# A change to a kernel

A Trainium2 kernel in raw Bass. Each change is traced through the code before it is run; then its result is given, and at the end why.

## The inputs

From the reference program:

~~~python
kernel_name = 'mk_xattn_ffn_d1_seqx_r4_8d4906'
~~~

The reference program's inputs, by name, type and shape:

~~~text
x: float32 [4, 1024, 256]
ctx_1024: float32 [4, 154, 256]
L0_xattn_Wk: float32 [256, 256]
L0_xattn_Wv: float32 [256, 256]
L0_xattn_bv: float32 [256]
L0_xattn_Wq: float32 [256, 256]
L0_xattn_bq: float32 [256]
L0_xattn_Wo: float32 [256, 256]
L0_xattn_bo: float32 [256]
L0_ffn_shared_w1: float32 [1024, 256]
L0_ffn_shared_w2: float32 [256, 1024]
L0_ffn_experts_w1: float32 [8, 1024, 256]
L0_ffn_experts_w2: float32 [8, 256, 1024]
L0_ffn_gate_w: float32 [8, 256]
~~~

## The kernel

This version passes the check below. Parts that the changes do not touch are left out, as marked.

~~~python
from contextlib import ExitStack
import concourse.bass as bass
from concourse import mybir
F32 = mybir.dt.float32
F16 = mybir.dt.float16
BF16 = mybir.dt.bfloat16
I32 = mybir.dt.int32
U32 = mybir.dt.uint32
ALU = mybir.AluOpType
ACT = mybir.ActivationFunctionType
AX = mybir.AxisListType
SUM = bass.bass_isa.ReduceOp.add
P = 128
def xattn_moe_kernel(nc, x, ctx_in, Wk, Wv, bv, Wq, bq, Wo, bo, sw1, sw2, ew1, ew2, gate_w, out):
    B, S, D = x.shape
    C = ctx_in.shape[1]
    E, HID, _ = ew1.shape
    KD = D // P
    KH = HID // P
    C2 = C - P
    NT = B * S // P
    JT = S // P
    R = 2 * P
    SHARED = B * S // R
    ROUTED = (2 * B * S + E * (R - 1)) // R
    SH1 = 9
    SH2 = SHARED - SH1
    NF = SHARED + ROUTED
    HALVES = 2 * ROUTED
    BANKS = HID * R // P // 512
    CB = KH // BANKS
    NS = E + 1
    SLOT = 4 * KD * HID
    EPS = 1e-5
    ROW_SCALE_LOG = 11
    ROW_SCALE = float(1 << ROW_SCALE_LOG)
    NEG_SCALE = -float(D) ** -0.5
# ... lines 38 to 43 stand in the diff
    sb_list = ExitStack()
    with sb_list as es:
        def sb(name, shape, dt):
# ... lines 47 to 49 left out
        rows_dram = nc.dram_tensor("ln_rows", [NT * P, 2 * D], F16, kind="Internal").ap()
# ... lines 51 to 54 left out
        work = sb("work", [P, 5120], F32)
# ... lines 56 to 79 left out
        tab = sb("tab", [P, 3, NF], F32)
        woff = sb("woff", [P, NF], I32)
        tok = sb("tok", [P, HALVES], U32)
        idx = sb("idx", [P, 2], U32)
        slot_u = sb("slot_u", [P, 2, NT], U32)
        gates = sb("gates", [P, 2, NT], F32)
        wflat = wts[:, :, :].rearrange("p s n -> p (s n)")
        NSL = NS - 1
        att = wts[:, NSL, :].bitcast(F32)
# ... lines 89 to 111 left out
        xn = work[:, 0:512].rearrange("p (u d) -> p u d", u=2)
        xnT = work[:, 512:1024].rearrange("p (u k t) -> p u k t", u=2, k=2)
        sc = work[:, 1024:1024 + 2 * C].rearrange("p (u c) -> p u c", u=2)
# ... lines 115 to 121 stand in the diff
                    t[:, 1024:2048].bitcast(F16).rearrange("p (u d) -> p u d", u=4))
        ln_beside = ln_buffers(work[:, 1920:3968])
# ... lines 124 to 132 stand in the diff
        def by_token(t):
            return t.rearrange("p (i e) -> p i e", e=E)
# ... lines 135 to 137 left out
        m1, m2, sel1, sel2, ex, den = (nt32[:, i, :] for i in range(6))
# ... lines 139 to 143 left out
        RC = 16
        CHUNKS = 2 * NT // RC
# ... lines 146 to 150 left out
        tkf = rout[:, 1280:1280 + 2 * HALVES]
# ... lines 152 to 157 left out
        ps = [es.enter_context(nc.psum_tensor(f"bank{i}", [P, 512], F32)) for i in range(8)]
# ... lines 159 to 163 left out
        pY, pT16 = ps[4], ps[5][:, :].bitcast(F16).rearrange("p (s k t) -> p s k t", s=2, k=2)
        pPre, pTot, pTok = ps[6], ps[7], ps[6]
        names = """x0 x1 x2 x3 w_in c_in b_in const_ready ones_ready u_ready bv_bc u_bc su_pe su_ev values_ready dchain
# ... lines 167 to 173 stand in the diff
        raw_in = [sm["raw_in0"], sm["raw_in1"]]
        rows_st = [sm[f"rows{i}"] for i in range(4)]
        grow_in = [sm[f"grow_in{i}"] for i in range(4)]
        block = es.enter_context(nc.Block())
        def alone(eng):
            eng.sem_inc(sm["passed"], 1)
# ... lines 180 to 185 stand in the diff
        def w1_part(slot_off, s, k, lo, n):
            at = slot_off + (s * KD + k) * HID + lo
            return wflat[:, bass.ds(at, n)]
        def w2_part(slot_off, s, c):
            at = slot_off + 2 * KD * HID + (s * KH + c) * D
            return wflat[:, bass.ds(at, D)]
        def tile_pairs(eng, lo, hi, body):
            if lo % 2 and lo < hi:
                body(lo, 1)
                lo += 1
            pairs = (hi - lo) // 2
            if pairs > 1:
                with eng.Fori(lo // 2, lo // 2 + pairs) as t:
                    body(2 * t, 0)
                    body(2 * t + 1, 1)
                lo += 2 * pairs
            while lo < hi:
                body(lo, lo % 2)
                lo += 1
        @block.sync
        def _(sp):
# ... lines 207 to 219 left out
            def load_w1(t, src):
                if not isinstance(t, int) or t > 0:
                    sp.wait_ge(sm["wt_ps"], 8 * t - 4)
                sp.dma_start(raws[0].rearrange("p (c d) -> p c d", c=KH), src).then_inc(raw_in[0], 16)
            def load_w2(t, src):
                if not isinstance(t, int) or t > 0:
                    sp.wait_ge(sm["wt_ps"], 8 * t)
                sp.dma_start(raws[1].rearrange("p (a h) -> p a h", a=KD), src).then_inc(raw_in[1], 16)
            load_w1(0, sw1.rearrange("(c p) d -> p c d", p=P))
            load_w2(0, sw2.rearrange("(a p) h -> p a h", p=P))
            def load_expert_w1(t):
                load_w1(t, ew1[bass.ds(t - 1, 1)].rearrange("a (c p) d -> p (a c) d", p=P))
            def load_expert_w2(t):
                load_w2(t, ew2[bass.ds(t - 1, 1)].rearrange("a (q p) h -> p (a q) h", p=P))
            def store_rows(z, w, zrow):
                sp.wait_ge(sm["z_lo"], AHEAD + z + 1)
# ... lines 236 to 252 stand in the diff
                sp.wait_ge(sm["y_done"], j + SH1 + 1)
                sp.dma_start(y_dram[bass.ds(j * R, R), :].rearrange("(h p) d -> p h d", p=P),
                             ybuf.rearrange("p (h d) -> p h d", h=2)).then_inc(sm["y_store"], 16)
            tile_pairs(sp, 0, ROUTED, store_y)
            for i in range(0, NT, 2):
                sp.wait_ge(sm["comb_done"], i + 2)
                if i // 2 >= SH1:
                    sp.wait_ge(sm["y_done"], ROUTED + i // 2 + 1)
# ... lines 261 to 263 left out
            sp.wait_ge(sm["out_st"], 16 * NT // 2)
        @block.gpsimd
        def _(pool):
            n = [0]
            def link(ins):
                n[0] += 1
                ins.then_inc(sm["pchain"], 1)
                pool.wait_ge(sm["pchain"], n[0])
# ... lines 272 to 290 left out
            def across(t, m):
                pool.wait_ge(sm["raw_sq"], 4 * t + 2 * m + 2)
                if not isinstance(t, int) or t > 0:
                    pool.wait_ge(sm["scale_ready"], 2 * t + m - 1)
                alone(pool)
                pool.partition_all_reduce(asq[:, m, :], psq[:, m, :], P, SUM)\
                    .then_inc(sm["all_sq"], 1)
            def low(z, w):
                pool.wait_ge(sm["z_hi"], z + 1)
                zf, _, zrow = ln_beside
# ... lines 301 to 314 stand in the diff
                pool.wait_ge(sm["xg_t"], tau)
                alone(pool)
                pool.dma_start(xg[:, :, :], rows_dram[bass.ds(i * R, R), :].rearrange("(h p) d -> p h d", p=P))\
                    .then_inc(sm["rows_in"], 32)
            def rows_by_slot(j, u):
                pool.wait_ge(sm["xg_t"], j + SH1)
                alone(pool)
                pool.tensor_copy(idx[:, :], tok[:, bass.ds(2 * j, 2)]).then_inc(sm["idx_ready"], 1)
                pool.wait_ge(sm["idx_ready"], j + 1)
                alone(pool)
                for h in range(2):
# ... lines 326 to 337 stand in the diff
                if i >= 4:
                    pool.wait_ge(sm["comb_done"], i - 3)
# ... lines 340 to 356 left out
        def _(pe):
# ... lines 358 to 360 left out
            def bank_read(step):
                batch, part = divmod(step - 9, 3)
# ... lines 363 to 460 left out
            def values(i, u, b):
                pe.wait_ge(sm["ptt_done"], 2 * i + 2)
                if not isinstance(i, int) or i > 0:
                    pe.wait_ge(sm["x2_done"], i)
                pe.matmul(pPV[:, 0:D], pT[:, u, 0, :], vct[:, bass.ds(b, 1), 0, :].rearrange("p a d -> p (a d)"),
                          start=True, stop=False)
                pe.matmul(pPV[:, 0:D], pT[0:C2, u, 1, :],
                          vct[0:C2, bass.ds(b, 1), 1, :].rearrange("p a d -> p (a d)"),
                          start=False, stop=True).then_inc(sm["pv_ps"], 1)
            def weight_bank(t, g):
# ... lines 471 to 476 left out
                for r in range(4):
                    if m == 0:
                        k, c = g // 2, (g % 2) * 4 + r
                        src = raws[0][:, c * D + k * P:c * D + (k + 1) * P]
                    else:
                        c, a = 2 * (g - 4) + r // 2, r % 2
                        src = raws[1][:, a * HID + c * P:a * HID + (c + 1) * P]
# ... lines 484 to 486 left out
            def step(i, t, s, b1, b3, beside=lambda place: None):
# ... lines 488 to 502 left out
            def transpose_z(z, w, bufs):
                pe.wait_ge(sm["z_done"], z + 1)
                for k in range(KD):
                    last = pe.transpose(pZT[:, k * P:(k + 1) * P],
                                        bufs[0][:, w % 2, k * P:(k + 1) * P], identf[:, :])
                last.then_inc(sm["zt_ps"], 1)
            def logits(z, w, bufs):
                pe.wait_ge(sm["ztt_done"], AHEAD + z + 1)
                for k in range(KD):
                    last = pe.matmul(pLG[:, bass.ds(z * E, E)], bufs[1][:, w % 2, k, :], gateT[:, k, :],
                                     start=(k == 0), stop=(k == 1))
# ... lines 514 to 537 stand in the diff
                    pe.wait_ge(sm["xt_done"], tau)
                if isinstance(tau, int) and tau == 1:
                    pe.wait_ge(sm["wlo"], 8 * NS)
                for h in range(2):
                    for s in range(2):
                        for k in range(KD):
                            last = pe.transpose(pT16[:, s, k, h * P:(h + 1) * P],
                                                xg[:, h, s * D + k * P:s * D + (k + 1) * P], ident16[:, :])
                last.then_inc(sm["xg_t"], 1)
            def up(tau, u, g, off):
                n = BANKS * tau + g
                if g == 0:
                    pe.wait_ge(sm["xt_done"], tau + 1)
                if not isinstance(tau, int) or tau > 0:
                    pe.wait_ge(sm["silu_done"], n - BANKS + 1)
                for r in range(CB):
                    c = g * CB + r
                    first = True
# ... lines 556 to 562 stand in the diff
                pe.wait_ge(sm["lo_done"], BANKS * tau + g + 1)
                if g == 0 and (not isinstance(tau, int) or tau > 0):
                    pe.wait_ge(sm["y_done"], tau)
                for r in range(CB):
                    c = g * CB + r
                    for sw, sh in ((0, 0), (0, 1), (1, 0)):
                        for h in range(2):
                            first = g == 0 and r == 0 and sw == 0 and sh == 0
                            last = pe.matmul(
                                pY[:, h * D:(h + 1) * D],
                                hring[:, g, sh, r * R + h * P:r * R + (h + 1) * P],
                                w2_part(off, sw, c), start=first and h == 0,
                                stop=(g == BANKS - 1 and r == CB - 1 and sw == 1), skip_group_check=True)
                last.then_inc(sm["y_ps"], 1)
            def offset(tau):
# ... lines 578 to 590 stand in the diff
                    down(tau - 1, 3, old)
                if more:
# ... lines 593 to 599 left out
            def fixed(tau):
# ... lines 601 to 607 left out
            def invert(c):
                pe.wait_ge(sm["oneh_ready"], c + 1)
                for q in range(RC):
                    for h in range(2):
                        last = pe.matmul(pTok[:, h * HALVES:(h + 1) * HALVES], oh_pos[:, q, :],
                                         oh_row[h][:, q, :], start=(c == 0 and q == 0 and h == 0),
                                         stop=(c == CHUNKS - 1 and q == RC - 1), skip_group_check=True)
                last.then_inc(sm["tok_ps"], 1)
# ... lines 616 to 629 stand in the diff
                        logits(z - 1, (z - 1) % 4, ln_last)
                    if z < NT:
                        transpose_z(z, z % 4, ln_last)
            ffn(0, 0, fixed, None, beside=lambda g: beside_first(0, g))
            for tau in range(1, SH1):
# ... lines 635 to 645 stand in the diff
            tile_pairs(pe, tau + 1, NF - 1, lambda tau, u: ffn(tau, u, fixed, fixed))
            ffn(NF - 1, (NF - 1) % 2, fixed, fixed, more=False)
# ... lines 648 to 650 left out
        def _(act):
            def take(step):
                act.wait_ge(sm["su_pe"], step + 1)
# ... lines 654 to 692 left out
            def weight_high(t, g):
                m, q = g // 4, pW[g]
                if g % 4 == 0:
                    act.wait_ge(sm["scale_ready"], 2 * t + m + 1)
                act.wait_ge(sm["wt_ps"], 8 * t + g + 1)
                alone(act)
                at = t * SLOT + (m * 2 * KD * HID) + (g % 4) * 512
                act.activation(wflat[:, bass.ds(at, 512)], q[:, :], ACT.Copy,
                               scale=wscale[:, m, bass.ds(t, 1)]).then_inc(sm["whi"], 1)
            def raw_squares(t, m, h):
                n = 4 * t + 2 * m + h
                act.wait_ge(raw_in[m], 16 * t + 16)
                if not isinstance(t, int) or t > 0:
                    act.wait_ge(sm["all_sq"], 2 * t + m - 1)
                if not isinstance(t, int) or n > 0:
                    act.wait_ge(sm["raw_sq"], n)
                act.activation(squares, raws[m][:, h * 1024:(h + 1) * 1024], ACT.Square,
                               accum_out=psq[:, m, h:h + 1]).then_inc(sm["raw_sq"], 1)
            def high(z, w, bufs):
                act.wait_ge(sm["z_done"], z + 1)
                act.wait_ge(rows_st[w % 4], 4 * (AHEAD + z - w % 4))
                act.activation(bufs[2][:, w % 4, 0:D], bufs[0][:, w % 2, :], ACT.Copy).then_inc(sm["z_hi"], 1)
            def z_to_sbuf(z, w, bufs):
                act.wait_ge(sm["zt_ps"], AHEAD + z + 1)
                act.wait_ge(sm["lg_ps"], AHEAD + z - 1)
                act.activation(bufs[1][:, w % 2, :, :].rearrange("p k t -> p (k t)"), pZT, ACT.Copy)\
                    .then_inc(sm["ztt_done"], 1)
            def att(i, b, j):
# ... lines 721 to 759 stand in the diff
                    n = BANKS * tau + g
                    act.wait_ge(sm["h_ps"], n + 1)
                    if not isinstance(tau, int) or n >= 2:
                        act.wait_ge(sm["lo_done"], n - 1)
                    alone(act)
                    act.activation(sring[:, g % 2, :], pH[g][:, :], ACT.Silu,
                                   scale=tab[:, 0, bass.ds(tau, 1)]).then_inc(sm["silu_done"], 1)
                    act.wait_ge(sm["silu_done"], n + 1)
# ... lines 768 to 770 left out
                    act.activation(hring[:, g, 0, :], sring[:, g % 2, :], ACT.Copy,
                                   scale=tab[:, 1, bass.ds(tau, 1)]).then_inc(sm["hi_done"], 1)
# ... lines 773 to 791 stand in the diff
        @block.vector
        def _(dve):
            n = [0]
            def link(ins):
# ... lines 796 to 819 stand in the diff
            dve.wait_ge(sm["ones_ready"], 1)
            dve.wait_ge(sm["b_in"], 64)
            link(dve.tensor_scalar(bvbc[:, 0, :], ones_f, bv_c[:, 0:1], None, ALU.mult))
            dve.tensor_scalar(bvbc[:, 1, :], ones_f, bv_c[:, 1:2], None, ALU.mult).then_inc(sm["bv_bc"], 1)
            for i in range(NT):
                if i % JT == 0:
                    dve.wait_ge(sm[f"x{i // JT}"], 16)
                last = dve.bn_stats(stats[:, i, :], xres[:, i, :])
            link(last)
# ... lines 829 to 835 stand in the diff
                dve.wait_ge(sm["su_ev"], 9)
                link(dve.tensor_tensor(vct[:, b, 0, :], q[:, 0:D], cbs, ALU.add))
                dve.tensor_tensor(vct[0:C2, b, 1, :], q[0:C2, D:2 * D], cbs[0:C2, :], ALU.add)\
                    .then_inc(sm["values_ready"], 1)
            def scale(t, m):
# ... lines 841 to 854 left out
            def weight_low(t, g):
                m, q = g // 4, pW[g]
                at = t * SLOT + (m * 2 * KD * HID) + (g % 4) * 512
                dve.wait_ge(sm["whi"], 8 * t + g + 1)
                dve.scalar_tensor_tensor(out=wflat[:, bass.ds(at + KD * HID, 512)], in0=q[:, :],
                                         scalar=wscale[:, m, bass.ds(t, 1)], in1=wflat[:, bass.ds(at, 512)],
                                         op0=ALU.mult, op1=ALU.subtract).then_inc(sm["wlo"], 1)
# ... lines 862 to 878 left out
            def add_attention(i, u):
                dve.wait_ge(sm["rinv_done"], i + 1)
                dve.wait_ge(sm["pv_ps"], i + 1)
                dve.scalar_tensor_tensor(out=row(i), in0=pPV[:, 0:D], scalar=rinv[:, u:u + 1], in1=row(i),
                                         op0=ALU.mult, op1=ALU.add).then_inc(sm["x2_done"], 1)
            def statistics(i):
                dve.wait_ge(sm["x2_done"], i + 1)
                alone(dve)
                dve.bn_stats(stats[:, bass.ds(i, 1), :].rearrange("p a s -> p (a s)"), row(i))\
# ... lines 888 to 894 stand in the diff
                dve.wait_ge(sm["z_lo"], AHEAD + z - 1)
                dve.tensor_scalar(bufs[0][:, w % 2, :], row(z), mean[:, bass.ds(z, 1)], rstd[:, bass.ds(z, 1)],
                                  ALU.subtract, ALU.mult).then_inc(sm["z_done"], 1)
            def low(z, w, bufs):
# ... lines 899 to 956 stand in the diff
            link(dve.tensor_scalar(hsc[:, :], wscale[:, 0, :], 2.0 ** -8, None, ALU.mult))
            link(dve.tensor_tensor(inv2[:, :], hsc[:, :], wscale[:, 1, :], ALU.mult))
            link(dve.tensor_scalar(inv2[:, :].bitcast(I32), inv2[:, :].bitcast(I32), -1.0, ONE2,
# ... lines 960 to 970 stand in the diff
                dve.scalar_tensor_tensor(out=hring[:, g, 1, :], in0=sring[:, g % 2, :],
                                         scalar=tab[:, 1, bass.ds(tau, 1)], in1=hring[:, g, 0, :],
                                         op0=ALU.mult, op1=ALU.subtract).then_inc(sm["lo_done"], 1)
            def add_shared(i, tau):
                dve.wait_ge(sm["y_ps"], BANKS * tau + BANKS)
                two = xres[:, bass.ds(2 * i, 2), :].rearrange("p a d -> p (a d)")
                dve.scalar_tensor_tensor(out=two, in0=pY[:, :], scalar=inv2[:, 0:1], in1=two,
                                         op0=ALU.mult, op1=ALU.add).then_inc(sm["y_done"], 1)
# ... lines 979 to 982 left out
            def expert_rows(tau):
                dve.wait_ge(sm["y_ps"], BANKS * tau + BANKS)
                if not isinstance(tau, int) or tau > SH1:
                    dve.wait_ge(sm["y_store"], 16 * (tau - SH1))
                dve.tensor_scalar(ybuf, pY[:, :], tab[:, 2, bass.ds(tau, 1)], None, ALU.mult)\
                    .then_inc(sm["y_done"], 1)
# ... lines 989 to 998 stand in the diff
                beside(2)
                hidden_low(tau, 3)
# ... lines 1001 to 1010 stand in the diff
                        second_norm(z + 1, (z + 1) % 4, ln_last)
                    low(z, z % 4, ln_last)
            def over_experts(t):
                return t.rearrange("p (i a) -> p i a", a=1).to_broadcast([P, NT, E])
            def choose():
                dve.wait_ge(sm["lg_ps"], AHEAD + NT)
                link(dve.tensor_copy(lg, pLG))
                first = efirst[:, :].rearrange("p (a e) -> p a e", a=1).to_broadcast([P, NT, E])
# ... lines 1019 to 1062 left out
            def one_hot(c):
# ... lines 1064 to 1066 left out
                if c:
                    dve.wait_ge(sm["tok_ps"], c)
# ... lines 1069 to 1071 left out
                link(dve.tensor_tensor(oh_row[0], iota_b[:, 0:HALVES].rearrange("p (a n) -> p a n", a=1)
                                       .to_broadcast([P, RC, HALVES]),
                                       spread(halff[:, k, i0:i0 + RC], HALVES), ALU.is_equal))
# ... lines 1075 to 1086 stand in the diff
                    return t.rearrange("p (a e) -> p a e", a=1).to_broadcast([P, ROUTED, E])
                link(dve.tensor_tensor(eoh, tiles(iot[:, :]), experts(cinc), ALU.is_ge))
                link(dve.tensor_reduce(ejf, eoh, AX.X, ALU.add))
                link(dve.tensor_scalar(ejf, ejf, float(E - 1), None, ALU.min))
                link(dve.tensor_scalar(woff[:, SH1:SH1 + ROUTED], ejf, 1.0, float(SLOT), ALU.add, ALU.mult))
                link(dve.tensor_tensor(eoh, experts(ioe[:, :]), tiles(ejf), ALU.is_equal))
# ... lines 1093 to 1103 stand in the diff
                if tau == 2:
# ... lines 1105 to 1113 stand in the diff
            def combine(i):
                q = i % 4
# ... lines 1116 to 1155 left out
~~~

## The check

Each version is built for the chip and then run in the instruction-level simulator with its race detector on. The run must end, and the outputs must be finite and agree with the reference within bounds. A version can fail by a data race, a semaphore race, a deadlock, NaN or inf, wrong values, a read of memory that it has not written, or a refusal by the build. The simulator fills memory that was never written with NaN and refuses most reads of bytes that still belong to an earlier tile.

## Change 1, to the kernel above

~~~diff
--- before.py
+++ after.py
@@ -38,6 +38,7 @@
     LAST = NT - JT
     GROUP = 4
     MOMENT_STEPS = 17
+    LN_LAG = 12
     AHEAD = 4
     CONSTANTS = 7
     assert KD == 2 and CB * R == 512 and D * 2 == 512 and NT % 4 == 0
@@ -115,7 +116,7 @@
         pT = work[:, 1408:1920].rearrange("p (u k t) -> p u k t", u=2, k=2)
         rout = sb("rout", [P, 2048], F32)
         raws = [stage[:, :], rout[:, :]]
-        squares = work[:, 3968:4480].bitcast(BF16)
+        squares = work[:, 4608:5120].bitcast(BF16)
         def ln_buffers(t):
             return (t[:, 0:512].rearrange("p (u d) -> p u d", u=2),
                     t[:, 512:1024].rearrange("p (u k t) -> p u k t", u=2, k=2),
@@ -124,9 +125,10 @@
         ln_last = ln_buffers(stage[:, :])
         hring = work[:, 0:2048].bitcast(F16).rearrange("p (g s n) -> p g s n", g=BANKS, s=2)
         sring = work[:, 2048:3072].rearrange("p (g n) -> p g n", g=2)
-        xT = work[:, 3072:4096].bitcast(F16).rearrange("p (u s k t) -> p u s k t", u=2, s=2, k=2)
+        xT = [work[:, a:a + 512].bitcast(F16).rearrange("p (s k t) -> p s k t", s=2, k=2)
+              for a in (4608, 3072)]
         xg = work[:, 4096:4608].bitcast(F16).rearrange("p (h d) -> p h d", h=2)
-        ybuf = work[:, 4608:5120]
+        ybuf = work[:, 3584:4096]
         def table(i):
             return rout[:, 256 * i:256 * (i + 1)]
         lg, tmp, oh1, oh2, lg2, incl, slotf, rmask = (table(i) for i in range(8))
@@ -167,7 +169,7 @@
             pchain raw_in0 raw_in1 raw_sq all_sq scale_step moment_step scale_ready wt_ps whi wlo xn_done xt_ps
             xnt_done sc_ps sc_sum sc_done exp_done pt_ps ptt_done pv_ps rinv_done x2_done stat_done
             z_done z_hi z_lo zt_ps ztt_done lg_ps rows0 rows1 rows2 rows3 gate_diff gate_exp mask_ready count_ps
-            oneh_ready tok_ps routed_ready tabs0 rows_in xg_t xt_done h_ps silu_done hi_done lo_done
+            oneh_ready tok_ps routed_ready slots_ready tabs0 rows_in xg_t xt_done h_ps silu_done hi_done lo_done
             y_ps y_done y_store idx_ready grow_in0 grow_in1 grow_in2 grow_in3 comb_part
             comb_done out_st passed""".split()
         sm = {n: sem(n) for n in names}
@@ -180,6 +182,10 @@
         def combined(m):
             ends = [0] + [min(-(-NT * q // (SH2 - 1)), 2 * (SH1 + q)) for q in range(1, SH2)] + [NT]
             return range(ends[m - 1], ends[m])
+        FULL = -(-LN_LAG // JT)
+        def of_first(b):
+            return isinstance(b, int) and b == 0
+        LAST_BANKS = ((0, 1, 2), (3, 4), (5, 6, 7))
         def last_norm(tau, g):
             z = LAST + BANKS * tau + g - 2
             return z if LAST <= z <= NT else None
@@ -236,17 +242,20 @@
                 sp.dma_start(rows_dram[bass.ds(z * P, P), :], zrow[:, w, :]).then_inc(rows_st[w], 16)
             for q in range(4):
                 sp.sem_inc(rows_st[q], 4 * AHEAD)
-            for t in (1, 2):
-                load_expert_w1(t)
-                load_expert_w2(t)
-            with sp.Fori(1, B) as b:
-                for h in range(2):
-                    load_expert_w1(2 * b + 1 + h)
-                    for q in range(2):
-                        store_rows(b * JT - JT + 4 * h + q, q, ln_beside[2])
-                    load_expert_w2(2 * b + 1 + h)
-                    for q in range(2, 4):
-                        store_rows(b * JT - JT + 4 * h + q, q, ln_beside[2])
+            SLOTS0 = LN_LAG // 4
+            for t in range(SLOTS0):
+                load_expert_w1(t + 1)
+                load_expert_w2(t + 1)
+            with sp.Fori(SLOTS0, NS - 1) as t:
+                z = 4 * t - LN_LAG
+                store_rows(z, 0, ln_beside[2])
+                load_expert_w1(t + 1)
+                store_rows(z + 1, 1, ln_beside[2])
+                store_rows(z + 2, 2, ln_beside[2])
+                load_expert_w2(t + 1)
+                store_rows(z + 3, 3, ln_beside[2])
+            for q in range(4):
+                store_rows(LAST - 4 + q, q, ln_beside[2])
             for z in range(LAST, NT):
                 store_rows(z, z % 4, ln_last[2])
             def store_y(j, u):
@@ -301,14 +310,26 @@
                 pool.tensor_tensor(zrow[:, w % 4, D:2 * D], zf[:, w % 2, :], zrow[:, w % 4, 0:D],
                                    ALU.subtract).then_inc(sm["z_lo"], 1)
             pool.sem_inc(sm["z_lo"], AHEAD)
-            for t, m in ((0, 0), (0, 1), (1, 0), (1, 1), (2, 0)):
-                across(t, m)
-            with pool.Fori(1, B) as b:
-                for w in range(JT):
-                    if w % 2 == 1:
-                        across(2 * b + (w + 1) // 4, (w + 1) // 2 % 2)
-                    low(b * JT - JT + w, w)
-            across(NS - 1, 1)
+            across(0, 0)
+            for t in range(LN_LAG // 4):
+                across(t, 1)
+                across(t + 1, 0)
+            def slot_part(t):
+                z = 4 * t - LN_LAG
+                low(z, 0)
+                across(t, 1)
+                low(z + 1, 1)
+                low(z + 2, 2)
+                if not isinstance(t, int):
+                    across(t + 1, 0)
+                low(z + 3, 3)
+            with pool.Fori(LN_LAG // 4, NS - 1) as t:
+                slot_part(t)
+            for q in range(2):
+                pool.wait_ge(rows_st[q], 4 * (AHEAD + 4))
+            pool.dma_start(xg[:, :, :], rows_dram[0:R, :].rearrange("(h p) d -> p h d", p=P))\
+                .then_inc(sm["rows_in"], 32)
+            slot_part(NS - 1)
             for q in range(4):
                 pool.wait_ge(rows_st[q], 4 * (AHEAD + LAST))
             def rows_in_order(i, tau, u):
@@ -326,12 +347,10 @@
                     pool.indirect_dma_start(xg[:, h, :], None, rows_dram,
                                             bass.IndirectOffsetOnAxis(idx[:, h:h + 1], 0))\
                         .then_inc(sm["rows_in"], 16)
-            pool.dma_start(xg[:, :, :], rows_dram[0:R, :].rearrange("(h p) d -> p h d", p=P))\
-                .then_inc(sm["rows_in"], 32)
             tile_pairs(pool, 1, SH1, lambda i, u: rows_in_order(i, i, u))
             for q in range(4):
                 pool.wait_ge(rows_st[q], 4 * (AHEAD + NT))
-            pool.wait_ge(sm["routed_ready"], 1)
+            pool.wait_ge(sm["slots_ready"], 1)
             tile_pairs(pool, 0, ROUTED, rows_by_slot)
             def gather_outputs(i):
                 q = i % 4
@@ -514,24 +533,32 @@
                 last.then_inc(sm["lg_ps"], 1)
             pe.sem_inc(sm["zt_ps"], AHEAD)
             pe.sem_inc(sm["lg_ps"], AHEAD)
-            for i in range(JT):
-                step(i, i // 4, i % 4, 0, 0)
-            with pe.Fori(1, B) as b:
+            def norm_beside(i, s):
+                z = i - LN_LAG
+                if not isinstance(i, int) or z > 0:
+                    logits(z - 1, (s + 3) % 4, ln_beside)
+                transpose_z(z, s, ln_beside)
+            def batch(b):
                 for j in range(JT):
+                    i = b * JT + j
                     def beside(place):
-                        if place == 0:
-                            if j > 0:
-                                logits(b * JT - JT + j - 1, j - 1, ln_beside)
-                            transpose_z(b * JT - JT + j, j, ln_beside)
-                    step(b * JT + j, b * (JT // 4) + j // 4, j % 4, b if j >= 1 else b - 1,
-                         b if j >= 3 else b - 1, beside)
-                logits(b * JT - 1, JT - 1, ln_beside)
-            for i in range(NT, NT + 3):
+                        if place == 0 and (not isinstance(i, int) or i >= LN_LAG):
+                            norm_beside(i, j % 4)
+                    step(i, b * (JT // 4) + j // 4, j % 4, b if j >= 1 or of_first(b) else b - 1,
+                         b if j >= 3 or of_first(b) else b - 1, beside)
+            for b in range(FULL):
+                batch(b)
+            with pe.Fori(FULL, B) as b:
+                batch(b)
+            for i in range(NT, NT + 4):
                 if i - 1 < NT:
                     scores(i - 1, (i - 1) % 2, B - 1)
                 if i - 2 < NT:
                     transpose_p(i - 2, i % 2)
-                values(i - 3, (i - 3) % 2, B - 1)
+                norm_beside(i, i % 4)
+                if i - 3 < NT:
+                    values(i - 3, (i - 3) % 2, B - 1)
+            logits(LAST - 1, 3, ln_beside)
             def transpose_rows(tau, u):
                 pe.wait_ge(sm["rows_in"], 32 * tau + 32)
                 if not isinstance(tau, int) or tau > 0:
@@ -556,7 +583,7 @@
                     for k in range(KD):
                         for sw, sx in ((0, 0), (0, 1), (1, 0)):
                             last = pe.matmul(pH[g][:, r * R:(r + 1) * R], w1_part(off, sw, k, c * P, P),
-                                             xT[:, u, sx, k, :], start=first, stop=(k == 1 and sw == 1))
+                                             xT[u][:, sx, k, :], start=first, stop=(k == 1 and sw == 1))
                             first = False
                 last.then_inc(sm["h_ps"], 1)
             def down(tau, g, off):
@@ -578,13 +605,17 @@
                 if isinstance(tau, int) and (tau < SH1 or tau >= SH1 + ROUTED):
                     return 0
                 return pe.value_load(woff[0:1, bass.ds(tau, 1)], min_val=0, max_val=E * SLOT)
-            def ffn(tau, u, now, before, more=True, beside=lambda g: None):
+            def ffn(tau, u, now, before, more=True, beside=lambda g: None, late=False):
                 off = now(tau)
+                if late:
+                    transpose_rows(tau, u)
+                    down(tau - 1, 2, before(tau - 1))
                 up(tau, u, 0, off)
                 beside(0)
                 if before is not None:
                     old = before(tau - 1)
-                    down(tau - 1, 2, old)
+                    if not late:
+                        down(tau - 1, 2, old)
                 up(tau, u, 1, off)
                 beside(1)
                 if before is not None:
@@ -616,14 +647,16 @@
             pe.wait_ge(sm["const_ready"], CONSTANTS)
             pe.wait_ge(sm["wlo"], 8 * (NS - 1))
             transpose_rows(0, 0)
-            for g in range(4):
+            for g in LAST_BANKS[0]:
                 if g == 1:
                     pe.wait_ge(sm["xt_done"], 1)
                 weight_bank(NS - 1, g)
             def beside_first(tau, g):
                 if tau == 0 and g < 2:
-                    for q in (0, 1):
-                        weight_bank(NS - 1, 4 + 2 * g + q)
+                    for q in LAST_BANKS[g + 1]:
+                        weight_bank(NS - 1, q)
+                if g == 3 and 5 <= tau < 5 + CHUNKS:
+                    invert(tau - 5)
                 z = last_norm(tau, g)
                 if z is not None:
                     if z > LAST:
@@ -635,11 +668,8 @@
                 ffn(tau, tau % 2, fixed, fixed, more=tau < SH1 - 1, beside=lambda g: beside_first(tau, g))
                 if tau == 3:
                     count()
-                if 5 <= tau < 5 + CHUNKS:
-                    invert(tau - 5)
-            transpose_rows(SH1, SH1 % 2)
             pe.wait_ge(sm["routed_ready"], 1)
-            ffn(SH1, SH1 % 2, offset, fixed)
+            ffn(SH1, SH1 % 2, offset, fixed, late=True)
             tile_pairs(pe, SH1 + 1, SH1 + ROUTED, lambda tau, u: ffn(tau, u, offset, offset))
             tau = SH1 + ROUTED
             ffn(tau, tau % 2, fixed, offset)
@@ -721,39 +751,37 @@
                 one = not isinstance(i, int)
                 s = j % 4
                 t, tp = b * (JT // 4) + j // 4, b * (JT // 4) + (j - 1) // 4
-                z = b * JT - JT + j
+                z = i - LN_LAG
                 if one or i < NT:
                     x_to_sbuf(i, s % 2)
                 if one or 0 < i <= NT:
                     weight_high(tp, 2 * ((j - 1) % 4) + 1)
                 if one or 0 <= i - 1 < NT:
                     exponentials(i - 1, (s - 1) % 2, (s - 1) % 4)
-                if (one or i < NT) and s % 2 == 1:
+                if (one or i < NT or s < 2) and s % 2 == 1:
                     raw_squares(t + s // 2, 1 - s // 2, 1)
-                if one:
-                    high(z, j, ln_beside)
+                if one or z >= 0:
+                    high(z, s, ln_beside)
                 if one or 0 <= i - 2 < NT:
                     p_to_sbuf(i - 2, s % 2)
                 if one or i < NT:
                     weight_high(t, 2 * s)
-                if one:
-                    z_to_sbuf(z, j, ln_beside)
-                if (one or i < NT) and s % 2 == 0:
+                if one or z >= 0:
+                    z_to_sbuf(z, s, ln_beside)
+                if (one or i < NT or s < 2) and s % 2 == 0:
                     raw_squares(t + s // 2, 1 - s // 2, 0)
             act.sem_inc(sm["ztt_done"], AHEAD)
             for h in range(2):
                 raw_squares(0, 0, h)
-            for j in range(JT):
-                att(j, 0, j)
-            with act.Fori(1, B) as b:
+            for i in range(FULL * JT):
+                att(i, i // JT, i % JT)
+            with act.Fori(FULL, B) as b:
                 for j in range(JT):
                     att(b * JT + j, b, j)
-            for j in range(2):
+            for j in range(4):
                 att(NT + j, B, j)
-            for h in range(2):
-                raw_squares(NS - 1, 1, h)
             act.wait_ge(sm["x2_done"], NT)
-            for g in range(4):
+            for g in LAST_BANKS[0]:
                 weight_high(NS - 1, g)
             def hidden(tau, u, beside=lambda g: None):
                 for g in range(BANKS):
@@ -773,19 +801,18 @@
                     beside(g)
             def beside_first(tau, g):
                 if tau == 0 and g < 2:
-                    for q in (0, 1):
-                        weight_high(NS - 1, 4 + 2 * g + q)
+                    for q in LAST_BANKS[g + 1]:
+                        weight_high(NS - 1, q)
                 z = last_norm(tau, g)
                 if z is not None and z < NT:
                     high(z, z % 4, ln_last)
                     z_to_sbuf(z, z % 4, ln_last)
-            act.wait_ge(sm["tabs0"], 1)
+            act.wait_ge(sm["tabs0"], 6)
             for tau in range(3):
                 hidden(tau, tau % 2, lambda g: beside_first(tau, g))
-            tile_pairs(act, 3, SH1 - 1, hidden)
             act.wait_ge(sm["gate_diff"], 1)
             act.activation(ex, m2, ACT.Exp, scale=1.0 / ROW_SCALE).then_inc(sm["gate_exp"], 1)
-            hidden(SH1 - 1, (SH1 - 1) % 2)
+            tile_pairs(act, 3, SH1, hidden)
             act.wait_ge(sm["routed_ready"], 1)
             tile_pairs(act, SH1, SH1 + ROUTED, hidden)
             tile_pairs(act, SH1 + ROUTED, NF, hidden)
@@ -796,24 +823,36 @@
                 n[0] += 1
                 ins.then_inc(sm["dchain"], 1)
                 dve.wait_ge(sm["dchain"], n[0])
-            def moments(at, n, target, step):
+            def moment_step(q, at, n, target, linked):
                 st, mu = stats[:, bass.ds(at, n), :], mean[:, bass.ds(at, n)]
                 y, a, v, b = rstd[:, bass.ds(at, n)], nt_a[:, 0:n], nt_v[:, 0:n], nt_b[:, 0:n]
                 k = 1.0 / target ** 2
-                step(dve.tensor_tensor(a, st[:, :, 1], st[:, :, 4], ALU.add))
-                step(dve.tensor_scalar(mu, a, 0.5, None, ALU.mult))
-                step(dve.tensor_tensor(a, st[:, :, 1], st[:, :, 4], ALU.subtract))
-                step(dve.scalar_tensor_tensor(out=b, in0=a, scalar=0.25 * k, in1=a, op0=ALU.mult, op1=ALU.mult))
-                step(dve.tensor_tensor(v, st[:, :, 2], st[:, :, 5], ALU.add))
-                step(dve.tensor_scalar(v, v, k / D, k * EPS, ALU.mult, ALU.add))
-                step(dve.tensor_tensor(v, v, b, ALU.add))
-                step(dve.tensor_scalar(b.bitcast(I32), v.bitcast(I32), -0.5, float(0x5F3759DF), ALU.mult, ALU.add))
-                for q in range(3):
-                    step(dve.scalar_tensor_tensor(out=a, in0=b, scalar=-0.5, in1=b, op0=ALU.mult, op1=ALU.mult))
-                    step(dve.tensor_tensor(a, a, v, ALU.mult))
-                    last = dve.scalar_tensor_tensor(out=b if q < 2 else y, in0=a, scalar=1.5, in1=b,
-                                                    op0=ALU.add, op1=ALU.mult)
-                    step(last)
+                if q == 0:
+                    linked(dve.tensor_tensor(a, st[:, :, 1], st[:, :, 4], ALU.add))
+                elif q == 1:
+                    linked(dve.tensor_scalar(mu, a, 0.5, None, ALU.mult))
+                elif q == 2:
+                    linked(dve.tensor_tensor(a, st[:, :, 1], st[:, :, 4], ALU.subtract))
+                elif q == 3:
+                    linked(dve.scalar_tensor_tensor(out=b, in0=a, scalar=0.25 * k, in1=a,
+                                                    op0=ALU.mult, op1=ALU.mult))
+                elif q == 4:
+                    linked(dve.tensor_tensor(v, st[:, :, 2], st[:, :, 5], ALU.add))
+                elif q == 5:
+                    linked(dve.tensor_scalar(v, v, k / D, k * EPS, ALU.mult, ALU.add))
+                elif q == 6:
+                    linked(dve.tensor_tensor(v, v, b, ALU.add))
+                elif q == 7:
+                    linked(dve.tensor_scalar(b.bitcast(I32), v.bitcast(I32), -0.5, float(0x5F3759DF),
+                                             ALU.mult, ALU.add))
+                elif (q - 8) % 3 == 0:
+                    linked(dve.scalar_tensor_tensor(out=a, in0=b, scalar=-0.5, in1=b,
+                                                    op0=ALU.mult, op1=ALU.mult))
+                elif (q - 8) % 3 == 1:
+                    linked(dve.tensor_tensor(a, a, v, ALU.mult))
+                else:
+                    linked(dve.scalar_tensor_tensor(out=b if q < MOMENT_STEPS - 1 else y, in0=a, scalar=1.5,
+                                                    in1=b, op0=ALU.add, op1=ALU.mult))
             def row(i):
                 return xres[:, bass.ds(i, 1), :].rearrange("p a d -> p (a d)")
             dve.memset(ones_f, 1.0).then_inc(sm["ones_ready"], 1)
@@ -829,7 +868,8 @@
             dve.wait_ge(sm["u_ready"], 1)
             link(dve.tensor_scalar(ubc[:, 0, :], ones_f, u_c[:, 0:1], None, ALU.mult))
             dve.tensor_scalar(ubc[:, 1, :], ones_f, u_c[:, 1:2], None, ALU.mult).then_inc(sm["u_bc"], 1)
-            moments(0, NT, 1.0, link)
+            for q in range(MOMENT_STEPS):
+                moment_step(q, 0, NT, 1.0, link)
             for b in range(B):
                 dve.wait_ge(sm["su_pe"], 9 + 3 * b + 3)
                 q = ps[(11 + 3 * b) % 4]
@@ -888,7 +928,7 @@
                     .then_inc(sm["stat_done"], 1)
             def rows_to_sbuf(tau, u):
                 dve.wait_ge(sm["xg_t"], tau + 1)
-                dve.tensor_copy(xT[:, u, :, :, :].rearrange("p s k t -> p (s k t)"),
+                dve.tensor_copy(xT[u].rearrange("p s k t -> p (s k t)"),
                                 pT16.rearrange("p s k t -> p (s k t)")).then_inc(sm["xt_done"], 1)
             def second_norm(z, w, bufs):
                 dve.wait_ge(sm["zt_ps"], AHEAD + z - 1)
@@ -899,58 +939,60 @@
                 dve.wait_ge(sm["z_hi"], z + 1)
                 dve.tensor_tensor(bufs[2][:, w % 4, D:2 * D], bufs[0][:, w % 2, :], bufs[2][:, w % 4, 0:D],
                                   ALU.subtract).then_inc(sm["z_lo"], 1)
-            def group_moments(g):
-                k = [0]
-                def step(ins):
-                    k[0] += 1
-                    ins.then_inc(sm["moment_step"], 1)
-                    dve.wait_ge(sm["moment_step"], g * MOMENT_STEPS + k[0])
-                dve.wait_ge(sm["stat_done"], (g + 1) * GROUP)
-                moments(g * GROUP, GROUP, ROW_SCALE, step)
-                assert k[0] == MOMENT_STEPS
+            def group_moment(g, q):
+                if q == 0:
+                    dve.wait_ge(sm["stat_done"], (g + 1) * GROUP)
+                else:
+                    dve.wait_ge(sm["moment_step"], g * MOMENT_STEPS + q)
+                moment_step(q, g * GROUP, GROUP, ROW_SCALE,
+                            lambda ins: ins.then_inc(sm["moment_step"], 1))
             def att(i, b, j):
                 one = not isinstance(i, int)
                 s, sp_ = j % 4, (j - 1) % 4
                 t, tp = b * (JT // 4) + j // 4, b * (JT // 4) + (j - 1) // 4
-                beside_ln = one or JT <= i < NT
+                moments_beside = one or i >= 2 * GROUP
+                def moment(place):
+                    q = 5 * s + place
+                    if moments_beside and q < MOMENT_STEPS:
+                        group_moment(b * (JT // GROUP) + j // GROUP - 2, q)
                 scored, added = one or 0 <= i - 1 < NT, one or 0 <= i - 4 < NT
-                if beside_ln:
-                    second_norm(b * JT - JT + j, j, ln_beside)
-                if (one or i < NT) and s % 2 == 0:
+                if one or i >= LN_LAG:
+                    dve.wait_ge(sm["moment_step"], MOMENT_STEPS * (b * (JT // GROUP) + j // GROUP - 2))
+                    second_norm(i - LN_LAG, s, ln_beside)
+                if s % 2 == 0:
                     scale(t, s // 2)
                 if one or 0 < i <= NT:
                     weight_low(tp, 2 * sp_)
+                moment(0)
                 if added:
                     row_factor(i - 4, s % 2, s)
                 if scored:
                     negated_scores(i - 1, (s - 1) % 2, b if j >= 1 else b - 1)
+                moment(1)
                 if added:
                     add_attention(i - 4, s % 2)
                 if scored:
                     score_maximum(i - 1, (s - 1) % 2)
+                moment(2)
                 if added:
                     statistics(i - 4)
+                moment(3)
                 if one or 0 < i <= NT:
                     weight_low(tp, 2 * sp_ + 1)
+                moment(4)
                 if one or i + 2 < NT:
                     normalize(i + 2, s % 2)
-                if s == 3 and (one or GROUP < i < NT):
-                    group_moments(b * (JT // GROUP) + j // GROUP - 1)
             normalize(0, 0)
             normalize(1, 1)
-            for j in range(JT):
-                att(j, 0, j)
-            with dve.Fori(1, B - 1) as b:
+            for i in range(FULL * JT):
+                att(i, i // JT, i % JT)
+            with dve.Fori(FULL, B - 1) as b:
                 for j in range(JT):
                     att(b * JT + j, b, j)
             for j in range(JT):
                 att(LAST + j, B - 1, j)
-            for j in range(4):
+            for j in range(3):
                 att(NT + j, B, j)
-            dve.wait_ge(sm["z_lo"], AHEAD + LAST)
-            rows_to_sbuf(0, 0)
-            scale(NS - 1, 0)
-            scale(NS - 1, 1)
             ONE2 = float(254 << 23)
             link(dve.tensor_scalar(inv1[:, :].bitcast(I32), wscale[:, 0, :].bitcast(I32), -1.0,
                                    ONE2 - float(ROW_SCALE_LOG << 23), ALU.mult, ALU.add))
@@ -960,11 +1002,15 @@
                                    ALU.mult, ALU.add))
             for a, z in ((0, SH1), (SH1 + ROUTED, NF)):
                 for q, src in enumerate((inv1, hsc, inv2)):
-                    link(dve.tensor_copy(tab[:, q, a:z], src[:, 0:1].to_broadcast([P, z - a])))
-            dve.memset(ybuf[:, 0:1], 0.0).then_inc(sm["tabs0"], 1)
-            for g in range(4):
+                    dve.tensor_copy(tab[:, q, a:z], src[:, 0:1].to_broadcast([P, z - a]))\
+                        .then_inc(sm["tabs0"], 1)
+            att(NT + 3, B, 3)
+            dve.wait_ge(sm["z_lo"], AHEAD + LAST)
+            dve.wait_ge(sm["raw_sq"], 4 * NS)
+            rows_to_sbuf(0, 0)
+            for g in LAST_BANKS[0]:
                 weight_low(NS - 1, g)
-            group_moments(NT // GROUP - 1)
+            dve.wait_ge(sm["moment_step"], MOMENT_STEPS * (NT // GROUP - 1))
             dve.wait_ge(sm["const_ready"], CONSTANTS)
             def hidden_low(tau, g):
                 dve.wait_ge(sm["hi_done"], BANKS * tau + g + 1)
@@ -989,10 +1035,10 @@
             def ffn(tau, u, finish, more=True, beside=lambda g: None):
                 hidden_low(tau, 0)
                 beside(0)
+                if finish is not None:
+                    finish(tau - 1)
                 hidden_low(tau, 1)
                 beside(1)
-                if finish is not None:
-                    finish(tau - 1)
                 if more:
                     rows_to_sbuf(tau + 1, 1 - u)
                 hidden_low(tau, 2)
@@ -1001,10 +1047,14 @@
                 beside(3)
             def beside_first(tau, g):
                 if tau == 0 and g < 2:
-                    for q in (0, 1):
-                        weight_low(NS - 1, 4 + 2 * g + q)
+                    for q in LAST_BANKS[g + 1]:
+                        weight_low(NS - 1, q)
                 if (tau, g) == (0, 1):
                     second_norm(LAST, 0, ln_last)
+                if (tau, g) == (0, 2):
+                    for q in range(MOMENT_STEPS):
+                        group_moment(NT // GROUP - 1, q)
+                    dve.wait_ge(sm["moment_step"], MOMENT_STEPS * (NT // GROUP))
                 z = last_norm(tau, g)
                 if z is not None and z < NT:
                     if z + 1 < NT:
@@ -1075,12 +1125,14 @@
                 link(dve.tensor_scalar(oh_row[1], oh_row[0], iota_p[:, 0:1], None, ALU.mult))
                 dve.tensor_tensor(oh_row[0], oh_row[0], spread(iot[:, i0:i0 + RC], HALVES), ALU.mult)\
                     .then_inc(sm["oneh_ready"], 1)
+            def slot_rows():
+                dve.wait_ge(sm["tok_ps"], CHUNKS)
+                link(dve.tensor_copy(tkf, pTok[:, 0:2 * HALVES]))
+                dve.scalar_tensor_tensor(out=tok[:, :], in0=tkf[:, 0:HALVES], scalar=float(P),
+                                         in1=tkf[:, HALVES:2 * HALVES], op0=ALU.mult, op1=ALU.add)\
+                    .then_inc(sm["slots_ready"], 1)
             def tables():
                 cinc = esm[:, 2, :]
-                dve.wait_ge(sm["tok_ps"], CHUNKS)
-                link(dve.tensor_copy(tkf, pTok[:, 0:2 * HALVES]))
-                link(dve.scalar_tensor_tensor(out=tok[:, :], in0=tkf[:, 0:HALVES], scalar=float(P),
-                                              in1=tkf[:, HALVES:2 * HALVES], op0=ALU.mult, op1=ALU.add))
                 def tiles(t):
                     return t.rearrange("p (j a) -> p j a", a=1).to_broadcast([P, ROUTED, E])
                 def experts(t):
@@ -1093,11 +1145,12 @@
                 for q, src in enumerate((inv1, hsc, inv2)):
                     link(dve.tensor_tensor(eot, eoh, experts(src[:, 1:NS]), ALU.mult))
                     link(dve.tensor_reduce(tab[:, q, SH1:SH1 + ROUTED], eot, AX.X, ALU.add))
+                dve.sem_inc(sm["routed_ready"], 1)
+            def gate_weights():
                 dve.wait_ge(sm["gate_exp"], 1)
                 link(dve.tensor_scalar(den, ex, 1.0, None, ALU.add))
                 link(dve.reciprocal(gates[:, 0, :], den))
-                dve.tensor_tensor(gates[:, 1, :], ex, gates[:, 0, :], ALU.mult)\
-                    .then_inc(sm["routed_ready"], 1)
+                link(dve.tensor_tensor(gates[:, 1, :], ex, gates[:, 0, :], ALU.mult))
             for tau in range(SH1):
                 ffn(tau, tau % 2, front if tau else None, more=tau < SH1 - 1,
                     beside=lambda g: beside_first(tau, g))
@@ -1105,9 +1158,12 @@
                     choose()
                 if tau == 3:
                     places()
+                if tau == 3:
+                    tables()
+                    gate_weights()
                 if 4 <= tau < 4 + CHUNKS:
                     one_hot(tau - 4)
-            tables()
+            slot_rows()
             rows_to_sbuf(SH1, SH1 % 2)
             ffn(SH1, SH1 % 2, front)
             tile_pairs(dve, SH1 + 1, SH1 + ROUTED, lambda tau, u: ffn(tau, u, expert_rows))
~~~

### Trace

1. The diff, hunk by hunk.
 - `LN_LAG = 12` is new. `squares` moves from work[3968:4480] to work[4608:5120].
 - `xT` becomes two views, work[4608:5120] (u=0) and work[3072:3584] (u=1). `ybuf` moves to work[3584:4096].
 - `slots_ready` is a new semaphore. `FULL`, `of_first` and `LAST_BANKS` are new helpers.
 - SP: stores and expert loads are re-interleaved over t, with stores of LAST-4..LAST-1 after the loop.
 - Pool: `across` and `low` are regrouped into `slot_part`. The row load of tile 0 moves ahead of `slot_part(NS - 1)` and of the `rows_st` waits at AHEAD+LAST.
 - PE: the norm lags by 12 tiles; bank order, `late` and the place of `invert` change.
 - ACT: `att` uses z = i-12; `tabs0` is awaited at 6; the Exp moves earlier.
 - DVE: moments are spread over places; the last batch, tables, gates and slot rows are reordered, and `finish` is earlier.

2. Sizes. `work[:, 512:1024]` with k=2 and D*2==512 give D=256. The old loops `2 * b + 1 + h` and `4 * h + q` give JT=8 and NS-1=2B. Every `invert` must fall in tau 5..8, which together with CHUNKS=2*NT/16=B fits B=4: NT=32, NS=9, LAST=24, FULL=2. BANKS=4.

3. Do the spread moments finish before the norms use them? At i=8, g=0 and the wait is `stat_done` 4; `statistics(i - 4)` has run through tile 3 at i=7, so it is met. At i=11, s=3, q=15 and 16 complete the 17 steps. At i=12 `second_norm(0)` waits 17. At i=35 z=23 waits 17*6=102, group 5, which holds tiles 20 to 23. Each step q after step 0 waits g*17+q, the completion of the step before. Group 6 ends at i=35, and `moment_step` 119 is awaited before z=24. Group 7 runs at (0,2), before z=28 at (1,1). This holds.

4. Can the Pool, ACT, DVE and SP orders deadlock? Slot t=3: `low(0)` needs `high(0)` at tile 12; `across(3, 1)` needs `raw_sq` 16, from tiles 12 and 13, and `scale(3, 1)` is at tile 14. `across(4, 0)` needs `raw_sq` 18 by tile 15, and `scale(4, 0)` is at tile 16. SP stores z=0, then loads w1(4) at `wt_ps` 28, then z=1, z=2, and w2(4) at 32. At the end, tiles 32 and 33 do `raw_squares(8, 1, ·)`, and tiles 32 and 34 do `scale(8, ·)`. No cycle appears.

5. `squares` against `xT[0]`, both at work[4608:5120]. `rows_to_sbuf(0, 0)` comes after `dve.wait_ge(sm["raw_sq"], 4 * NS)`, which is 36, the total number of square instructions. That closes it.

6. `xg` at work[4096:4608] is now filled early. `ln_beside` ends at 3968 and `squares` has left the region. The rows read are 0..255, and the waits `rows_st[0..1] >= 4*(4+4)=32` show z=0 and z=1 stored: 16 from the `sem_inc` plus one 16 each. A z=4 store cannot overtake, since `high(4)` waits for `rows_st[0]` at 32. The early load itself is sound.

7. What else rested on the old position of that load? Formerly Pool waited for all four `rows_st` at 4*(AHEAD+LAST)=112, then loaded tile 0. Thus `rows_in`, `xg_t`, `xt_done`, `h_ps` and every FFN write followed the completed stores of z=20..23. Now `rows_in` for tile 0 precedes that wait. The stores read `zrow` of `ln_beside`: work[1920+1024+256w], so w=0 (z=20) is words 2944:3200. `sring` g=0 is 2048:2560, g=1 is 2560:3072. So `sring[:, 1, :]` overlaps z=20's row at 2944:3072.

8. Question: does the Silu of tau=0, g=1 still follow the completion of the z=20 store? Its waits are `act.wait_ge(sm["h_ps"], n + 1)` with n=1; the `lo_done` wait applies only for n>=2. ACT's own earlier waits: `high(20)` waits `rows_st[0]` at 4*(4+20)=96, which counts stores through z=16. `high(24)` waits 112, but it sits in `beside(2)` of tau=0, after g=1's Silu. `tabs0` 6 comes from DVE copies.

9. Through `h_ps` 2: PE's `up(0, 0, 0)` waits `xt_done` 1, from `rows_to_sbuf(0, 0)`. Ahead of it DVE waits `z_lo` 28 and `raw_sq` 36. `z_lo` 28 says that Pool wrote the lower halves of z=20..23; SP issues the store only after `z_lo` 25 and nothing in this path reads its completion. `xg_t` 1 comes from the early load, which asks `rows_st` only for 32. Pool's `low` waits only for `z_hi`; `z_hi` 24 comes from `high(23)`, which asks `rows_st[3]` for 96, through z=19.

10. Could Pool's later wait at 112 help? It precedes `rows_in_order(1, ...)`, hence `rows_in` of tile 1. DVE takes `rows_to_sbuf(1, 1)` after `hidden_low(0, 1)`, which needs g=1's Silu. On PE the printed `more` branch also follows `up(tau, u, 1, off)`. So this wait protects `xT[1]` at 3072:3584 and the later `ybuf`, but not the g=1 Silu. The waits of `weight_bank` are partly left out; the printed weight protocol concerns `wt_ps`, `whi`, `wlo` and raw loads.

11. The Trainium skill's DMA page makes only the full completion semaphore proof that a DMA has finished; issue by SP does not show that the source has been read. Hence the store of z=20 (SBUF read) and the Silu write of words 2944:3072 are unordered. In time the store usually ends long before, so values would probably come out right, but the race detector judges order.

12. Remaining places. `tables` moves before `one_hot`; `routed_ready` is raised after linked operations, and `gate_diff` is raised by `choose()` at tau 2, before ACT's Exp blocks hidden(3): no cycle. `invert(0)` at (5,3) follows `one_hot(0)` after tau 4, and `one_hot(1)` waits `tok_ps` 1. `finish` before `hidden_low(tau, 1)` needs `down(tau - 1, 3)`, which needs no current low half beyond tau-1. `late` transposes tile 9 first, and DVE's `rows_to_sbuf(SH1)` follows `slot_rows`. `slots_ready` precedes Pool's read of `tok`. ln_last in `stage` is written at (0,1) after `weight_low` of banks 5..7, so PE's reads of `raws[0]` are done.

13. Weighing: deadlock, indices and the new buffers close. One fault remains and is a property of the order on any schedule: the z=20 row store reads `zrow` while nothing orders ACT's first write of `sring` g=1. The forecast is a data race in SBUF.

Verdict before the run: it fails with a data race (chance of passing: 14 in 100).

### Result

The version failed with a data race.

~~~text
RaceCondition: Single-core race (core 0)
WRITE(work) without proper synchronization with prior op READ(work) that updates rows0 to 112, but this WRITE only waited on rows0 >= 96. The prior op is SDMA packets on HWDGE queue of SP (qSPDynamicHW) engines 0,1,2,3,4,5,6,7,8,9,10,11,12,13,14,15 (#58 on engine 0).
Prior Instruction I-162 :  SP DMACopy wait:S[z_lo]>=25 out=[dt.float16@ln_rows_set+1310720:[[512, 128], [1, 512]]] in=[dt.float16@work_set+5888:[[10240, 128], [1, 512]]] queue=qSPDynamicHW mode=Copy oob_is_err=True cce_op=AluOpType.bypass single_packet=False ant_dge_precooked=True  update:S[rows0]+=16
Current Instruction I-5941 : ACT Activation out=[dt.float32@work_set+2560:[[5120, 128], [1, 512]]] in=[dt.float32@bank1_set:[[512, 128], [1, 512]], 0, dt.float32@tab_set:[[165, 128], [1, 1]], 0] func=ActivationFunctionType.Silu  update:S[silu_done]++1
~~~

## Trying a fix

Steps 7 to 9 found this fault. The reader is the SP store of z=20, `work_set+5888` in halves, word 2944, raising `rows0` to 112. The writer is I-5941, the Silu of `sring[:, 1, :]` at words 2560:3072; 96 is ACT's wait in `high(20)`. ACT must wait for 112 before that Silu. Only `zrow` slot 0 overlaps it, so one wait keeps the early load.

~~~diff
--- before.py
+++ after.py
@@ -809,4 +809,5 @@
                     z_to_sbuf(z, z % 4, ln_last)
             act.wait_ge(sm["tabs0"], 6)
+            act.wait_ge(rows_st[0], 4 * (AHEAD + LAST))
             for tau in range(3):
                 hidden(tau, tau % 2, lambda g: beside_first(tau, g))
~~~

The count 112 is 16 plus six stores, z=0 to 20, so the Silu follows the full read of slot 0. The z=24 store comes after ACT's `high(24)`, so its increment is ordered after the wait. SP can issue z=20 before any FFN work, so no cycle appears. `xT[1]` and `ybuf` remain behind Pool's four waits. The risk is a second fault in left-out buffers, such as those of `tables` or the weight banks. Chance of passing: 84 in 100.

The patched version passed the check.

The pass confirms that the added wait closes the reported race and leaves no other fault that the check finds; the patched version was not run on a chip. The patch cures the fault by ordering the Silu after the store's completion. The wait need not stand on ACT, as the try says: before the change Pool's wait gave the same order through a chain of semaphores. It stands before the whole loop, so `hidden(0, 0)` also waits at g=0, although `sring[:, 0, :]` at words 2048:2560 misses the row; that overlap is given up. The early load and the rest of the change stay.

## Why change 1 failed

Before the change, Pool's waits on all four `rows_st` at `4 * (AHEAD + LAST)` came ahead of the tile 0 load, so that load's completion carried the order to the Silu through `rows_in`, `xg_t`, `xt_done` and `h_ps`.

The deciding rule, from the DMA page of the Trainium skill, is that the full completion count orders a DMA. A chip lacks this order too, so the stored row could be corrupted.

The trace in hindsight. The forecast was right. Steps 7 and 8 decided the case and hold: the moved load drops the order that Pool's wait gave, and ACT had waited for too low a count. Step 9 rightly takes `z_lo` and `z_hi` as no sign of the store's completion, and step 10 rightly limits Pool's later wait to `xT[1]` and `ybuf`. Step 12's place for `gate_diff`, in `choose()`, rests on left-out lines. The pass of the patched version bears out steps 3, 4, 5, 6 and 12 for the simulator only: no deadlock and no second race was reported there.

To carry over. When a load is moved ahead of a semaphore wait, list every later access that was ordered only through that load. Check each one that writes the source bytes of a DMA, or reads or writes its destination bytes, against that DMA's full completion count, awaited directly or through a chain of semaphores.
